# A change to a kernel

A Trainium2 kernel in Tile for eight cores. Each change is traced through the code before it is run; then its result is given, and at the end why.

## The inputs

From the reference program:

~~~python
kernel_name = 'mk_xattn_ffn_d1_seqx_r4_360664'
~~~

The reference program's inputs, by name, type and shape, before any split over the cores:

~~~text
x: bfloat16 [4, 512, 512]
ctx_1024: bfloat16 [4, 512, 256]
L0_xattn_Wq: bfloat16 [512, 512]
L0_xattn_bq: bfloat16 [512]
L0_xattn_Wk: bfloat16 [256, 512]
L0_xattn_bk: bfloat16 [512]
L0_xattn_Wv: bfloat16 [256, 512]
L0_xattn_bv: bfloat16 [512]
L0_xattn_Wkv_dca: bfloat16 [256, 1024]
L0_xattn_bkv_dca: bfloat16 [1024]
L0_xattn_qn_w: bfloat16 [32]
L0_xattn_qn_b: bfloat16 [32]
L0_xattn_kn_w: bfloat16 [32]
L0_xattn_kn_b: bfloat16 [32]
L0_xattn_kn_dca_w: bfloat16 [32]
L0_xattn_kn_dca_b: bfloat16 [32]
L0_xattn_Wo: bfloat16 [512, 512]
L0_xattn_bo: bfloat16 [512]
L0_ffn_Wr: bfloat16 [512, 7]
L0_ffn_br: bfloat16 [7]
L0_ffn_gate_bias: bfloat16 [7]
L0_ffn_Wup: bfloat16 [7, 512, 512]
L0_ffn_bup: bfloat16 [7, 512]
L0_ffn_Wgate: bfloat16 [7, 512, 512]
L0_ffn_bgate: bfloat16 [7, 512]
L0_ffn_Wdown: bfloat16 [7, 512, 512]
L0_ffn_bdown: bfloat16 [7, 512]
L0_ffn_Wsu: bfloat16 [512, 512]
L0_ffn_bsu: bfloat16 [512]
L0_ffn_Wsg: bfloat16 [512, 512]
L0_ffn_bsg: bfloat16 [512]
L0_ffn_Wsd: bfloat16 [512, 512]
L0_ffn_bsd: bfloat16 [512]
~~~

## The kernel

This version passes the check below. Lines that stand in the diff are not repeated here, as marked.

~~~python
import numpy as np
import ml_dtypes
import concourse.bass as bass
from concourse.libnrt import PhysicalAddress, TRN2_NUM_CORES_PER_NODE, get_dma_mask_from_physical, logical_to_physical_core_id
import concourse.tile as tile
from concourse import mybir
BF = mybir.dt.bfloat16
F32 = mybir.dt.float32
AF = mybir.ActivationFunctionType
OP = mybir.AluOpType
AX = mybir.AxisListType
C_ID, C_CEN, C_B, C_EARLY, C_TRI, C_ONE, C_IOTA, C_MASK, C_END = 0, 128, 256, 320, 320, 448, 576, 704, 706
def input_shard_spec():
    return {
        "x": (("core_a", "core_b"), "hbm", None),
        "ctx_1024": (("core_a", "core_b"), None, None),
    }
def _consts():
    p = np.arange(128)
    t = np.zeros((128, C_END), np.float32)
    t[:, C_ID:C_ID + 128] = np.eye(128)
    same = (p[:, None] // 32) == (p[None, :] // 32)
# ... lines 23 to 29 stand in the diff
    t[:, C_MASK] = p < 112
    t[:, C_MASK + 1] = p >= 112
    e = np.zeros((16, 512), np.float32)
    for g in range(4):
        for m in range(128):
            e[4 * g + m // 32, g * 128 + m] = 1.0
    return t.astype(ml_dtypes.bfloat16), e.astype(ml_dtypes.bfloat16)
def kernel(tc, ins, outs):
    nc = tc.nc
    out = outs[0]
    cst_np, exp_np = _consts()
    cst_d = nc.inline_tensor(cst_np, name="cst_tab")
    exp_d = nc.inline_tensor(exp_np, name="exp_tab")
    W = {k: _ap(ins["L0_xattn_" + k]) for k in ("Wq", "bq", "Wk", "bk", "Wv", "bv", "Wkv_dca", "bkv_dca",
                                          "qn_w", "qn_b", "kn_w", "kn_dca_w", "Wo", "bo")}
    F = {k: _ap(ins["L0_ffn_" + k]) for k in ("Wr", "br", "gate_bias", "Wup", "bup", "Wgate", "bgate", "Wdown",
                                         "bdown", "Wsu", "bsu", "Wsg", "bsg", "Wsd", "bsd")}
    with (
        tc.sbuf_pool(name="wts", bufs=1) as wp,
        tc.sbuf_pool(name="acts", bufs=1) as ap,
        tc.sbuf_pool(name="work", bufs=3) as kp,
        tc.psum_pool(name="ps", bufs=1) as pp,
    ):
        pre = tc.sbuf_pool(name="pre", bufs=1)
        pq = pre.__enter__()
        def big(dt=F32):
            return pp.tile([128, 2, 512], dt, name="big", tag="big", bufs=2)
        def one(shape=(128, 512), dt=F32):
            return pp.tile(list(shape), dt, name="one", tag="one", bufs=4)
        nc.scalar.preload_act_table_set("natural_log_exp_and_others")
        wz = pq.tile([128, 512], BF, name="wz")
        nc.vector.memset(wz[:], 0.0)
        wps = one()
# ... lines 63 to 129 stand in the diff
        ones = cst2[:, C_ONE - C_EARLY:C_ONE - C_EARLY + 128]
        iota = cst2[:, C_IOTA - C_EARLY:C_IOTA - C_EARLY + 128]
        cmask = cst2[:, C_MASK - C_EARLY:C_MASK - C_EARLY + 2]
# ... lines 133 to 217 stand in the diff
        lnv = ap.tile([16, 768], F32, name="lnv")
        rstd = ap.tile([16, 768], BF, name="rstd")
        nc.scalar.activation(out=lnv[:, 0:512], in_=stk[0:16, :], func=AF.Ln, bias=eps[0:16, 1:2])
# ... lines 221 to 240 stand in the diff
        for t in range(5):
            ps = one()
            for k in range(2):
                if t < 4:
                    lhs = yt[:, k, t * 128:(t + 1) * 128] if t < 3 else ym3[:, k, :]
                    nc.tensor.matmul(ps[:], lhs, wkv_h[:, k, :, 1, :], start=(k == 0), stop=(k == 1))
# ... lines 247 to 268 stand in the diff
                for kt in range(4):
                    for j in range(2):
                        b = 32 * (2 * pr + j)
# ... lines 272 to 365 stand in the diff
                    nc.tensor.matmul(pu[:, i, :], wu[e][:, k, i * 128:(i + 1) * 128], xg[:, k, n0:n0 + nt],
# ... lines 367 to 392 stand in the diff
            selp = fp.tile([128, 2, 128], BF, name="selp")
            for t in range(2):
                nc.vector.tensor_scalar(out=sel[:, t, :], in0=iota, scalar1=posm[:, t, e - 1:e], scalar2=None,
                                        op0=OP.is_equal)
                nc.vector.tensor_scalar(out=selp[:, t, :], in0=iota, scalar1=posm[:, t, e - 1:e],
                                        scalar2=prob[:, t, e - 1:e], op0=OP.is_equal, op1=OP.mult)
            px = big()
            for k in range(4):
                for t in range(2):
                    nc.tensor.matmul(px[:, 0, k * 128:(k + 1) * 128], xn2[:, t, k * 128:(k + 1) * 128], sel[:, t, :],
                                     start=(t == 0), stop=(t == 1))
            xg = fp.tile([128, 4, 128], BF, name="xg")
            nc.scalar.copy(out=xg[:].rearrange("p k n -> p (k n)"), in_=px[:, 0, :])
            for t in range(2):
                nc.tensor.matmul(px[:, 1, t * 128:(t + 1) * 128], selp[:, t, :], ident, start=True, stop=True)
# ... lines 408 to 414 stand in the diff
            cs = slice(c * 256, (c + 1) * 256)
            acc = one((128, 2, 256))
            for t in range(2):
                nc.tensor.matmul(acc[:, t, :], probT[:, t * 128:(t + 1) * 128], bd[:, cs], start=(t == 0), stop=False,
                                 skip_group_check=True)
                for k in range(4):
                    nc.tensor.matmul(acc[:, t, :], gs[:, k, t * 128:(t + 1) * 128], wdn[0][:, k, cs], start=False,
                                     stop=False, skip_group_check=True)
            for e0 in range(1, 8, 2):
                es = [e for e in (e0, e0 + 1) if e < 8]
                pe = big()
                for i, e in enumerate(es):
                    for k in range(4):
                        nc.tensor.matmul(pe[:, 0, i * 256:(i + 1) * 256], gTs[e][:, k, :], wdn[e][:, k, cs],
                                         start=(k == 0), stop=(k == 3))
                eo = fp.tile([128, 512], BF, name="eo")
                n = 256 * len(es)
                if e0 % 4 == 1:
                    nc.scalar.copy(out=eo[:, 0:n], in_=pe[:, 0, 0:n])
                else:
                    nc.vector.tensor_copy(out=eo[:, 0:n], in_=pe[:, 0, 0:n])
                for i, e in enumerate(es):
                    for t in range(2):
                        nc.tensor.matmul(acc[:, t, :], selTs[e][:, t, :], eo[:, i * 256:(i + 1) * 256], start=False,
                                         stop=(e == 7), skip_group_check=True)
            nc.vector.tensor_tensor(out=mine[c][:], in0=acc[:], in1=x1[:, :, cs], op=OP.add)
        every = [fp.tile([128, 7, 512], BF, name=f"every{c}", bufs=1) for c in range(2)]
        for c in range(2):
            nc.gpsimd.memset(every[c][:], 0.0)
        with tc.collective(replica_groups=[list(range(8))], shared_outs=[e[:] for e in every], sems=2) as cc:
            for arm in tc.SwitchCoreId([mybir.EngineType.Pool]):
                rank, root, masks = routes(arm)
                if not rank:
                    cc.wait_entry_barrier(synchronizes=[])
                for c in range(2):
                    if rank:
                        cc.remote_dma(every[c][:, rank - 1, :], mine[c][:].rearrange("p t d -> p (t d)"),
                                      remote_sem=cc.sems[c], pid=root, routing_id=arm.pa.rid,
                                      dma_engine_mask=masks[rank])
                    else:
                        cc.wait_inc(cc.sems[c], sum(bin(m).count("1") for m in masks[1:]), acquire=[every[c][:]])
        orow = out.rearrange("b (hb t p) d -> p (b hb) t d", hb=2, t=2)
        for c in range(2):
            cs = slice(c * 256, (c + 1) * 256)
            nc.sync.dma_start(out=orow[:, 0, :, cs], in_=mine[c][:])
            nc.sync.dma_start(out=orow[:, 1:8, :, cs], in_=every[c][:].rearrange("p r (t d) -> p r t d", t=2))
        ffn.__exit__(None, None, None)
def routes(arm):
    phys = [logical_to_physical_core_id(lg, arm.node_id_4, trn_type="TRN2") for lg in range(TRN2_NUM_CORES_PER_NODE)]
    first = arm.logical - arm.logical % 8
    masks = [get_dma_mask_from_physical(phys[first + r], phys[first]) for r in range(8)]
    return arm.logical % 8, PhysicalAddress.from_phys(phys[first]).pnc, masks
def dep(tc, later, earlier, sync):
    tc.add_manual_dep(later.ins, earlier.ins.name,
                      mybir.DependencyInfo(mybir.DependencyClass.Sync if sync else mybir.DependencyClass.NoSync,
                                           mybir.DependencyReason.DATA), reason="order")
def x_rows(x):
    return x[0].rearrange("(t p) d -> p t d", p=128)
def _ap(h):
    return h[tuple(slice(None) for _ in h.shape)]
~~~

## The check

Each version is built for the chip and then run in the instruction-level simulator with its race detector on. The run must end, and the outputs must be finite and agree with the reference within bounds. A version can fail by a data race, a semaphore race, a deadlock, NaN or inf, wrong values, a read of memory that it has not written, or a refusal by the build. The simulator fills memory that was never written with NaN and refuses most reads of bytes that still belong to an earlier tile. Tile gives a tile its slot at its first write; tiles of one tag take their slots in the order in which the code first writes them, while other ready work may be reordered; a deadlock over slots is found when the kernel is built.

## Change 1, to the kernel above

~~~diff
--- before.py
+++ after.py
@@ -23,7 +23,7 @@
     t[:, C_CEN:C_CEN + 128] = np.eye(128) - same / 32.0
     t[:, C_TRI:C_TRI + 128] = p[:, None] <= p[None, :]
     t[:, C_ONE:C_ONE + 128] = 1.0
-    t[:, C_IOTA:C_IOTA + 128] = p[None, :]
+    t[:, C_IOTA:C_IOTA + 128] = p[None, :] + 1
     for g in range(4):
         for h in range(16):
             t[:, C_B + g * 16 + h] = ((p // 32 + 4 * g) == h) / 32.0
@@ -63,67 +63,77 @@
         for _ in range(10):
             nc.tensor.matmul(wps[:], wz[:, 0:128], wz[:], start=True, stop=True)
         x_sb = pq.tile([128, 2, 512], BF, name="x_sb")
-        nc.sync.dma_start(out=x_sb[:], in_=x_rows(ins["x"]))
+        y_sb = pq.tile([128, 4, 256], BF, name="y_sb")
         cst = wp.tile([128, C_EARLY], BF, name="cst")
-        nc.scalar.dma_start(out=cst[:], in_=cst_d[:, 0:C_EARLY])
-        y_sb = pq.tile([128, 4, 256], BF, name="y_sb")
-        nc.sync.dma_start(out=y_sb[:], in_=ins["ctx_1024"][0].rearrange("(k p) d -> p k d", p=128))
+        cst2 = wp.tile([128, C_END - C_EARLY], BF, name="cst2")
         wkv = wp.tile([128, 2, 1024], BF, name="wkv")
-        nc.scalar.dma_start(out=wkv[:, :, 0:512], in_=W["Wk"].rearrange("(k p) d -> p k d", p=128))
-        rows = wp.tile([24, 128], BF, name="rows")
-        for i, b in ((4, "bk"), (8, "bv")):
-            v = W[b].rearrange("(g hh two d) -> two g hh d", g=2, hh=4, two=2)
-            for two in range(2):
-                nc.gpsimd.dma_start(
-                    out=rows[i + 2 * two:i + 2 * two + 2, :].rearrange("g (hh d) -> g hh d", hh=4), in_=v[two])
-        nc.sync.dma_start(out=wkv[:, :, 512:1024], in_=W["Wv"].rearrange("(k p) d -> p k d", p=128))
         wd = wp.tile([128, 2, 1024], BF, name="wd")
-        nc.scalar.dma_start(out=wd[:, :, 0:512], in_=W["Wkv_dca"][:, 0:512].rearrange("(k p) d -> p k d", p=128))
         wq = wp.tile([128, 4, 512], BF, name="wq")
-        nc.sync.dma_start(out=wq[:], in_=W["Wq"].rearrange("(k p) d -> p k d", p=128))
-        nc.gpsimd.dma_start(out=rows[12:20, :], in_=W["bkv_dca"].rearrange("(g p) -> g p", p=128))
+        wo = wp.tile([128, 4, 512], BF, name="wo")
+        etab = wp.tile([16, 512], BF, name="etab")
+        vrow = wp.tile([16, 3, 32], BF, name="vrow")
+        rows = wp.tile([16, 128], BF, name="rows")
+        rows2 = wp.tile([9, 128], BF, name="rows2")
+        frows = wp.tile([64, 128], BF, name="frows")
+        bd = wp.tile([8, 512], BF, name="bd")
+        bo_row = wp.tile([1, 512], BF, name="bo_row")
+        wr = wp.tile([128, 4, 16], BF, name="wr")
+        rbr = wp.tile([2, 16], BF, name="rbr")
+        kt = lambda a: a.rearrange("(k p) d -> p k d", p=128)
+        bk_v = W["bk"].rearrange("(g hh two d) -> two g hh d", g=2, hh=4, two=2)
+        bv_v = W["bv"].rearrange("(g hh two d) -> two g hh d", g=2, hh=4, two=2)
+        nc.vector.memset(wr[:], 0.0)
+        nc.vector.memset(rbr[:], 0.0)
+        nc.vector.memset(rbr[0:1, 15:16], -3.0e38)
+        big_loads = []
+        def load(eng, out_ap, in_ap, behind=3):
+            d = eng.dma_start(out=out_ap, in_=in_ap)
+            if len(big_loads) >= behind:
+                dep(tc, d, big_loads[-behind], True)
+            big_loads.append(d)
+        load(nc.sync, y_sb[:], kt(ins["ctx_1024"][0]), 9)
+        load(nc.scalar, cst[:], cst_d[:, 0:C_EARLY], 9)
+        load(nc.sync, x_sb[:], x_rows(ins["x"]), 9)
+        for i in range(2):
+            nc.gpsimd.dma_start(out=rows[4 + 2 * i:6 + 2 * i, :].rearrange("g (hh d) -> g hh d", hh=4),
+                                in_=(bk_v, bv_v)[0][i] if i == 0 else bv_v[0])
+        nc.gpsimd.dma_start(out=rows[8:12, :], in_=W["bkv_dca"][0:512].rearrange("(g p) -> g p", p=128))
         nc.gpsimd.dma_start(out=rows[0:4, :], in_=W["bq"].rearrange("(g p) -> g p", p=128))
-        for i, b in ((20, "qn_w"), (21, "qn_b"), (22, "kn_w"), (23, "kn_dca_w")):
-            eng = nc.gpsimd if i < 22 else nc.sync
-            eng.dma_start(out=rows[i:i + 1, :].rearrange("a (r d) -> a r d", r=4),
-                          in_=W[b].unsqueeze(0).unsqueeze(0).to_broadcast([1, 4, 32]))
-        etab = wp.tile([16, 512], BF, name="etab")
+        load(nc.scalar, wkv[:, :, 0:512], kt(W["Wk"]), 9)
+        load(nc.sync, wkv[:, :, 512:1024], kt(W["Wv"]), 9)
+        load(nc.scalar, wd[:, :, 0:512], kt(W["Wkv_dca"][:, 0:512]), 9)
+        load(nc.sync, wq[:], kt(W["Wq"]), 4)
         nc.gpsimd.dma_start(out=etab[:], in_=exp_d[:, :])
-        nc.sync.dma_start(out=wd[:, :, 512:1024], in_=W["Wkv_dca"][:, 512:1024].rearrange("(k p) d -> p k d", p=128))
-        wo = wp.tile([128, 4, 512], BF, name="wo")
-        nc.sync.dma_start(out=wo[:], in_=W["Wo"].rearrange("(k p) d -> p k d", p=128))
-        cst2 = wp.tile([128, C_END - C_EARLY], BF, name="cst2")
-        nc.sync.dma_start(out=cst2[:], in_=cst_d[:, C_EARLY:C_END])
-        bo_bc = wp.tile([128, 512], BF, name="bo_bc")
-        nc.gpsimd.dma_start(out=bo_bc[:], in_=W["bo"].unsqueeze(0).to_broadcast([128, 512]))
-        rb = wp.tile([128, 16], BF, name="rb")
-        nc.gpsimd.dma_start(out=rb[:, 0:7], in_=F["br"].unsqueeze(0).to_broadcast([128, 7]))
-        nc.gpsimd.dma_start(out=rb[:, 8:15], in_=F["gate_bias"].unsqueeze(0).to_broadcast([128, 7]))
-        wr = wp.tile([128, 4, 8], BF, name="wr")
+        for i, b in enumerate(("kn_w", "kn_dca_w", "qn_w")):
+            nc.gpsimd.dma_start(out=vrow[:, i, :], in_=W[b].unsqueeze(0).to_broadcast([16, 32]))
+        nc.gpsimd.dma_start(out=rows2[8:9, :].rearrange("a (r d) -> a r d", r=4),
+                            in_=W["qn_b"].unsqueeze(0).unsqueeze(0).to_broadcast([1, 4, 32]))
+        load(nc.sync, wd[:, :, 512:1024], kt(W["Wkv_dca"][:, 512:1024]), 4)
+        load(nc.sync, cst2[:], cst_d[:, C_EARLY:C_END], 4)
+        load(nc.sync, wo[:], kt(W["Wo"]), 4)
+        for i, v in enumerate((bk_v, bv_v)):
+            nc.gpsimd.dma_start(out=rows2[2 * i:2 * i + 2, :].rearrange("g (hh d) -> g hh d", hh=4), in_=v[1])
+        nc.gpsimd.dma_start(out=rows2[4:8, :], in_=W["bkv_dca"][512:1024].rearrange("(g p) -> g p", p=128))
+        nc.gpsimd.dma_start(out=bo_row[:], in_=W["bo"].unsqueeze(0))
         nc.gpsimd.dma_start(out=wr[:, :, 0:7], in_=F["Wr"].rearrange("(k p) e -> p k e", p=128))
-        frows = wp.tile([64, 128], BF, name="frows")
+        for o, b in ((0, "br"), (8, "br")):
+            nc.gpsimd.dma_start(out=rbr[0:1, o:o + 7], in_=F[b].unsqueeze(0))
+        nc.gpsimd.dma_start(out=rbr[1:2, 8:15], in_=F["gate_bias"].unsqueeze(0))
         nc.gpsimd.dma_start(out=frows[0:28, :], in_=F["bup"].rearrange("e (g p) -> (e g) p", p=128))
         nc.gpsimd.dma_start(out=frows[28:32, :], in_=F["bsu"].rearrange("(g p) -> g p", p=128))
         nc.gpsimd.dma_start(out=frows[32:60, :], in_=F["bgate"].rearrange("e (g p) -> (e g) p", p=128))
         nc.gpsimd.dma_start(out=frows[60:64, :], in_=F["bsg"].rearrange("(g p) -> g p", p=128))
-        bd = wp.tile([8, 512], BF, name="bd")
         nc.gpsimd.dma_start(out=bd[0:7, :], in_=F["bdown"][:, :])
         nc.gpsimd.dma_start(out=bd[7:8, :], in_=F["bsd"].unsqueeze(0))
         wu, wg, wdn = [], [], []
         names = [("Wsu", "Wsg", "Wsd", None)] + [("Wup", "Wgate", "Wdown", e) for e in range(7)]
-        loads = []
         for cols in ((0, 1), (2,)):
             for nms in names:
                 e = nms[3]
                 for j in cols:
-                    lst = (wu, wg, wdn)[j]
                     t = wp.tile([128, 4, 512], BF, name=f"{nms[j]}{e}")
-                    src = F[nms[j]] if e is None else F[nms[j]][e]
-                    d = nc.sync.dma_start(out=t[:], in_=src.rearrange("(k p) d -> p k d", p=128))
-                    if len(loads) >= 2:
-                        dep(tc, d, loads[-2], True)
-                    loads.append(d)
-                    lst.append(t)
+                    load(nc.sync, t[:], kt(F[nms[j]] if e is None else F[nms[j]][e]))
+                    (wu, wg, wdn)[j].append(t)
         ident = cst[:, C_ID:C_ID + 128]
         cen = cst[:, C_CEN:C_CEN + 128]
         tri = cst2[:, C_TRI - C_EARLY:C_TRI - C_EARLY + 128]
@@ -133,85 +143,90 @@
         eps = wp.tile([128, 2], F32, name="eps")
         nc.vector.memset(eps[:, 0:1], 1e-5)
         nc.vector.memset(eps[:, 1:2], 1e-6)
+        ym3 = ap.tile([128, 2, 128], BF, name="ym3")
+        yd3 = ap.tile([128, 2, 128], BF, name="yd3")
+        nc.vector.memset(ym3[:], 0.0)
+        nc.vector.memset(yd3[:], 0.0)
+        prob = ap.tile([128, 2, 8], F32, name="prob")
+        pb = ap.tile([128, 2, 8], BF, name="pb")
+        nc.vector.memset(prob[:], 1.0)
+        nc.vector.memset(pb[:], 1.0)
+        v012 = ap.tile([128, 3, 16, 33], BF, name="v012")
+        v3 = ap.tile([128, 16, 66], BF, name="v3")
+        nc.vector.memset(v012[:, :, :, 32:33], 1.0)
         def ln_stats(src, eps_ap, out2):
             st = kp.tile([128, 6], F32, name="st")
             nc.vector.bn_stats(out=st[:], in_=src)
             nc.vector.bn_aggr(out=out2[:, 0:2], in_=st[:])
             nc.scalar.activation(out=out2[:, 2:3], in_=out2[:, 1:2], func=AF.Ln, bias=eps_ap)
             return nc.scalar.activation(out=out2[:, 3:4], in_=out2[:, 2:3], func=AF.Exp, scale=-0.5)
+        yt = ap.tile([128, 2, 512], BF, name="yt")
+        for k in range(2):
+            ps = one((128, 512), BF)
+            for t in range(4):
+                nc.tensor.transpose(ps[:, t * 128:(t + 1) * 128], y_sb[:, t, k * 128:(k + 1) * 128], ident)
+            nc.scalar.copy(out=yt[:, k, :], in_=ps[:])
         xnt = ap.tile([128, 4, 256], BF, name="xnt")
         for t in range(2):
             s4 = kp.tile([128, 4], F32, name="s4")
             ln_stats(x_sb[:, t, :], eps[:, 0:1], s4)
             xn = kp.tile([128, 512], BF, name="xn")
-            nc.vector.tensor_scalar(out=xn[:], in0=x_sb[:, t, :], scalar1=s4[:, 0:1], scalar2=s4[:, 3:4],
-                                    op0=OP.subtract, op1=OP.mult)
+            ap_ins = nc.vector.tensor_scalar(out=xn[:], in0=x_sb[:, t, :], scalar1=s4[:, 0:1], scalar2=s4[:, 3:4],
+                                             op0=OP.subtract, op1=OP.mult)
             ps = one((128, 4, 128), BF)
             for k in range(4):
                 nc.tensor.transpose(ps[:, k, :], xn[:, k * 128:(k + 1) * 128], ident)
-            if t == 0:
-                nc.vector.tensor_copy(out=xnt[:, :, t * 128:(t + 1) * 128], in_=ps[:])
-            else:
-                nc.scalar.copy(out=xnt[:, :, t * 128:(t + 1) * 128], in_=ps[:])
-        yt = ap.tile([128, 2, 512], BF, name="yt")
-        ym3 = ap.tile([128, 2, 128], BF, name="ym3")
-        yd3 = ap.tile([128, 2, 128], BF, name="yd3")
-        nc.gpsimd.memset(ym3[:], 0.0)
-        nc.gpsimd.memset(yd3[:], 0.0)
-        for k in range(2):
-            ps = one((128, 512), BF)
-            for t in range(4):
-                nc.tensor.transpose(ps[:, t * 128:(t + 1) * 128], y_sb[:, t, k * 128:(k + 1) * 128], ident)
-            if k == 0:
-                nc.scalar.copy(out=yt[:, k, :], in_=ps[:])
-            else:
-                nc.vector.tensor_copy(out=yt[:, k, :], in_=ps[:])
-        nc.gpsimd.tensor_copy(out=ym3[:, :, 0:112], in_=yt[:, :, 384:496])
-        nc.gpsimd.tensor_copy(out=yd3[:, :, 112:128], in_=yt[:, :, 496:512])
-        xb = ap.tile([128, 2, 512], F32, name="xb")
-        xb_ins = [nc.gpsimd.tensor_add(out=xb[:, t, :], in0=x_sb[:, t, :], in1=bo_bc[:]) for t in range(2)]
-        rt = wp.tile([128, 24], F32, name="rt")
-        ps = one((128, 24), BF)
-        nc.tensor.transpose(ps[:], rows[:], ident[0:24, 0:24])
+            nc.vector.tensor_copy(out=xnt[:, :, t * 128:(t + 1) * 128], in_=ps[:])
+        rt = wp.tile([128, 16], F32, name="rt")
+        ps = one((128, 16), BF)
+        nc.tensor.transpose(ps[:], rows[:], ident[0:16, 0:16])
         nc.vector.tensor_copy(out=rt[:], in_=ps[:])
-        bk_m = [rt[:, i:i + 1] for i in (4, 5, 8, 9)]
-        bvt = wp.tile([128, 4], F32, name="bvt")
-        nc.gpsimd.tensor_add(out=bvt[:, 0:2], in0=rt[:, 6:8], in1=rt[:, 16:18])
-        nc.gpsimd.tensor_add(out=bvt[:, 2:4], in0=rt[:, 10:12], in1=rt[:, 18:20])
+        bk_m = [rt[:, 4 + g:5 + g] for g in range(4)]
         wkv_h = wkv[:].rearrange("p k (h two d) -> p k h two d", two=2, d=32)
         wk = wp.tile([128, 2, 512], BF, name="wk")
-        for half in range(2):
-            nc.vector.tensor_copy(
-                out=wk[:, :, half * 256:(half + 1) * 256].rearrange("p k (h d) -> p k h d", d=32),
-                in_=wkv_h[:, :, half * 8:(half + 1) * 8, 0, :])
-        raw = [pq.tile([128, 768], BF, name=f"raw{g}") for g in range(4)]
+        with tc.issue_after(ap_ins.ins):
+            for half in range(2):
+                nc.vector.tensor_copy(
+                    out=wk[:, :, half * 256:(half + 1) * 256].rearrange("p k (h d) -> p k h d", d=32),
+                    in_=wkv_h[:, :, half * 8:(half + 1) * 8, 0, :])
+        et3 = wp.tile([16, 3, 512], BF, name="et3")
+        for i in range(3):
+            nc.gpsimd.tensor_mul(out=et3[:, i, :].rearrange("p (h d) -> p h d", d=32),
+                                 in0=etab[:].rearrange("p (h d) -> p h d", d=32),
+                                 in1=vrow[:, i, :].unsqueeze(1).to_broadcast([16, 16, 32]))
+        raw = pq.tile([128, 4, 768], BF, name="raw")
         cw = [pq.tile([128, 768], BF, name=f"cw{g}") for g in range(4)]
         sq = [pq.tile([128, 768], BF, name=f"sq{g}") for g in range(4)]
         qk = [ap.tile([128, 768], BF, name=f"qk{g}") for g in range(4)]
-        stk = one()
-        stq = one((128, 256))
+        psd = one((128, 4, 16))
+        for g in range(4):
+            for k in range(2):
+                nc.tensor.matmul(psd[:, g, :], wd[:, k, g * 128:(g + 1) * 128], yt[:, k, 496:512],
+                                 start=(k == 0), stop=(k == 1))
+        nc.vector.tensor_tensor(out=raw[:, :, 496:512], in0=psd[:],
+                                in1=rt[:, 8:12].unsqueeze(2).to_broadcast([128, 4, 16]), op=OP.add)
         for g in range(4):
             sl = slice(g * 128, (g + 1) * 128)
             ps = one()
             for k in range(2):
                 nc.tensor.matmul(ps[:, 0:496], wk[:, k, sl], yt[:, k, 0:496], start=(k == 0), stop=(k == 1))
-            for k in range(2):
-                nc.tensor.matmul(ps[:, 496:512], wd[:, k, sl], yt[:, k, 496:512], start=(k == 0), stop=(k == 1))
-            nc.scalar.activation(out=raw[g][:, 0:496], in_=ps[:, 0:496], func=AF.Identity, bias=bk_m[g])
-            nc.vector.tensor_scalar(out=raw[g][:, 496:512], in0=ps[:, 496:512], scalar1=rt[:, 12 + g:13 + g],
-                                    scalar2=None, op0=OP.add)
+            nc.scalar.activation(out=raw[:, g, 0:496], in_=ps[:, 0:496], func=AF.Identity, bias=bk_m[g])
             ps = one((128, 256))
             for k in range(4):
                 nc.tensor.matmul(ps[:], wq[:, k, sl], xnt[:, k, :], start=(k == 0), stop=(k == 3))
-            nc.vector.tensor_scalar(out=raw[g][:, 512:768], in0=ps[:], scalar1=rt[:, g:g + 1], scalar2=None,
-                                    op0=OP.add)
+            nc.scalar.activation(out=raw[:, g, 512:768], in_=ps[:], func=AF.Identity, bias=rt[:, g:g + 1])
+        stk = one()
+        stq = one((128, 256))
+        for g in range(4):
             psc = big()
-            nc.tensor.matmul(psc[:, 0, :], cen, raw[g][:, 0:512], start=True, stop=True)
-            nc.tensor.matmul(psc[:, 1, 0:256], cen, raw[g][:, 512:768], start=True, stop=True)
-            nc.scalar.copy(out=cw[g][:, 0:512], in_=psc[:, 0, :])
-            nc.vector.tensor_copy(out=cw[g][:, 512:768], in_=psc[:, 1, 0:256])
-            nc.gpsimd.tensor_mul(out=sq[g][:, 0:512], in0=cw[g][:, 0:512], in1=cw[g][:, 0:512])
-            nc.vector.tensor_mul(out=sq[g][:, 512:768], in0=cw[g][:, 512:768], in1=cw[g][:, 512:768])
+            psf = psc[:].rearrange("p a b -> p (a b)")
+            nc.tensor.matmul(psc[:, 0, :], cen, raw[:, g, 0:512], start=True, stop=True)
+            nc.tensor.matmul(psc[:, 1, 0:256], cen, raw[:, g, 512:768], start=True, stop=True)
+            if g % 2:
+                nc.scalar.copy(out=cw[g][:], in_=psf[:, 0:768])
+            else:
+                nc.vector.tensor_copy(out=cw[g][:], in_=psf[:, 0:768])
+            nc.vector.tensor_mul(out=sq[g][:], in0=cw[g][:], in1=cw[g][:])
             bsel = cst[:, C_B + g * 16:C_B + (g + 1) * 16]
             nc.tensor.matmul(stk[0:16, :], bsel, sq[g][:, 0:512], start=(g == 0), stop=(g == 3))
             nc.tensor.matmul(stq[0:16, :], bsel, sq[g][:, 512:768], start=(g == 0), stop=(g == 3))
@@ -221,20 +236,25 @@
         nc.scalar.activation(out=rstd[:, 0:512], in_=lnv[:, 0:512], func=AF.Exp, scale=-0.5)
         nc.scalar.activation(out=lnv[:, 512:768], in_=stq[0:16, :], func=AF.Ln, bias=eps[0:16, 1:2])
         nc.scalar.activation(out=rstd[:, 512:768], in_=lnv[:, 512:768], func=AF.Exp, scale=-0.5)
+        rt2 = wp.tile([128, 9], F32, name="rt2")
+        ps = one((128, 9), BF)
+        nc.tensor.transpose(ps[:], rows2[:], ident[0:9, 0:9])
+        nc.vector.tensor_copy(out=rt2[:], in_=ps[:])
+        bvt = wp.tile([128, 4], F32, name="bvt")
+        nc.gpsimd.tensor_add(out=bvt[:], in0=rt2[:, 0:4], in1=rt2[:, 4:8])
+        nc.gpsimd.tensor_copy(out=wr[:, :, 8:15], in_=wr[:, :, 0:7])
         def expand(g):
             sl = slice(g * 128, (g + 1) * 128)
             psc = big()
-            nc.tensor.matmul(psc[:, 0, :], etab[:, sl], rstd[:, 0:512], start=True, stop=True)
-            nc.tensor.matmul(psc[:, 1, 0:256], etab[:, sl], rstd[:, 512:768], start=True, stop=True)
             psf = psc[:].rearrange("p a b -> p (a b)")
-            for lo, hi, w in ((0, 496, 22), (496, 512, 23), (512, 768, 20)):
-                nc.vector.scalar_tensor_tensor(out=qk[g][:, lo:hi], in0=psf[:, lo:hi], scalar=rt[:, w:w + 1],
-                                               in1=cw[g][:, lo:hi], op0=OP.mult, op1=OP.mult)
-            nc.vector.tensor_scalar(out=qk[g][:, 512:768], in0=qk[g][:, 512:768], scalar1=rt[:, 21:22], scalar2=None,
+            nc.tensor.matmul(psf[:, 0:496], et3[:, 0, sl], rstd[:, 0:496], start=True, stop=True)
+            nc.tensor.matmul(psf[:, 496:512], et3[:, 1, sl], rstd[:, 496:512], start=True, stop=True)
+            nc.tensor.matmul(psf[:, 512:768], et3[:, 2, sl], rstd[:, 512:768], start=True, stop=True)
+            nc.vector.tensor_mul(out=qk[g][:], in0=psf[:, 0:768], in1=cw[g][:])
+            nc.vector.tensor_scalar(out=qk[g][:, 512:768], in0=qk[g][:, 512:768], scalar1=rt2[:, 8:9], scalar2=None,
                                     op0=OP.add)
-        v012 = ap.tile([128, 3, 16, 33], BF, name="v012")
-        v3 = ap.tile([128, 16, 66], BF, name="v3")
-        nc.gpsimd.memset(v012[:, :, :, 32:33], 1.0)
+        nc.gpsimd.tensor_copy(out=ym3[:, :, 0:112], in_=yt[:, :, 384:496])
+        nc.gpsimd.tensor_copy(out=yd3[:, :, 112:128], in_=yt[:, :, 496:512])
         nc.gpsimd.tensor_copy(out=v3[:, :, 32:33], in_=cmask[:, 0:1].unsqueeze(1).to_broadcast([128, 16, 1]))
         nc.gpsimd.tensor_copy(out=v3[:, :, 65:66], in_=cmask[:, 1:2].unsqueeze(1).to_broadcast([128, 16, 1]))
         expand(0)
@@ -247,22 +267,22 @@
                 else:
                     nc.tensor.matmul(ps[:], yd3[:, k, :], wd[:, k, 512:1024], start=(k == 0), stop=(k == 1))
             dst = v012[:, t, :, 0:32] if t < 3 else (v3[:, :, 0:32] if t == 3 else v3[:, :, 33:65])
-            src = ps[:].rearrange("p (h d) -> p h d", d=32)
-            nc.vector.tensor_copy(out=dst, in_=src)
+            nc.vector.tensor_copy(out=dst, in_=ps[:].rearrange("p (h d) -> p h d", d=32))
         for g in range(1, 4):
             expand(g)
         x1 = ap.tile([128, 2, 512], F32, name="x1")
         xn2 = ap.tile([128, 2, 512], BF, name="xn2")
         xt2 = ap.tile([128, 4, 256], BF, name="xt2")
         mask = ap.tile([128, 2, 8], BF, name="mask")
-        prob = ap.tile([128, 2, 8], F32, name="prob")
         probT = ap.tile([8, 256], BF, name="probT")
         posm = ap.tile([128, 2, 8], F32, name="posm")
         lall = ap.tile([128, 2, 4, 8], F32, name="lall")
-        rl = ap.tile([128, 2, 4, 8], F32, name="rl")
-        tms = {}
+        ctxt = ap.tile([128, 2, 4, 128], BF, name="ctxt")
+        pos, tms, pas = {}, {}, {}
         def attend(t, g):
-            po = one((128, 4, 66))
+            po = one((128, 392))
+            pos[t, g] = po
+            pov = po[:, 0:264].rearrange("p (h m d) -> p h m d", h=4, m=2)
             for pr in range(2):
                 s = big()
                 pt = kp.tile([128, 2, 512], BF, name="pt")
@@ -272,94 +292,75 @@
                         nc.tensor.matmul(s[:, j, kt * 128:(kt + 1) * 128],
                                          qk[g][b:b + 32, kt * 128:(kt + 1) * 128],
                                          qk[g][b:b + 32, 512 + t * 128:512 + (t + 1) * 128], start=True, stop=True)
-                last = nc.scalar.activation(out=pt[:], in_=s[:], func=AF.Exp, scale=float(32 ** -0.5))
+                nc.scalar.activation(out=pt[:], in_=s[:], func=AF.Exp, scale=float(32 ** -0.5))
                 for j in range(2):
                     hh = 2 * pr + j
                     h = 4 * g + hh
-                    nc.tensor.matmul(po[:, hh, :], pt[:, j, 384:512], v3[:, h, :], start=True, stop=False)
+                    nc.tensor.matmul(po[:, 66 * hh:66 * hh + 66], pt[:, j, 384:512], v3[:, h, :], start=True, stop=False)
                     for kt in range(3):
-                        nc.tensor.matmul(po[:, hh, 0:33], pt[:, j, kt * 128:(kt + 1) * 128], v012[:, kt, h, :],
-                                         start=False, stop=(kt == 2))
-            pov = po[:].rearrange("p h (m d) -> p h m d", m=2)
-            la = lall[:, t, g, :].rearrange("p (h m) -> p h m", m=2)
-            ra = rl[:, t, g, :].rearrange("p (h m) -> p h m", m=2)
-            nc.vector.tensor_copy(out=la.unsqueeze(3), in_=pov[:, :, :, 32:33])
-            nc.vector.reciprocal(out=ra, in_=la)
-            tm = kp.tile([128, 2, 4, 32], BF, name="tm", bufs=8)
+                        nc.tensor.matmul(po[:, 66 * hh:66 * hh + 33], pt[:, j, kt * 128:(kt + 1) * 128],
+                                         v012[:, kt, h, :], start=False, stop=(kt == 2))
+            rl = kp.tile([128, 4, 2], F32, name="rl")
+            nc.vector.reciprocal(out=rl[:].unsqueeze(3), in_=pov[:, :, :, 32:33])
+            tm = kp.tile([128, 2, 4, 32], BF, name="tm")
             nc.vector.tensor_tensor(out=tm[:].rearrange("p m h d -> p h m d"), in0=pov[:, :, :, 0:32],
-                                    in1=ra.unsqueeze(3).to_broadcast([128, 4, 2, 32]), op=OP.mult)
+                                    in1=rl[:].unsqueeze(3).to_broadcast([128, 4, 2, 32]), op=OP.mult)
+            nc.vector.tensor_copy(out=lall[:, t, g, :].rearrange("p (h m) -> p h m", m=2).unsqueeze(3),
+                                  in_=pov[:, :, :, 32:33])
             tms[t, g] = tm
-            return last
-        def after(t):
-            ctxt = ap.tile([128, 4, 128], BF, name=f"ctxt{t}")
-            pct = one((128, 4, 128))
-            for g in range(4):
-                for m in range(2):
-                    nc.tensor.matmul(pct[:, g, :], tms[t, g][:, m].rearrange("p h d -> p (h d)"), ident,
-                                     start=(m == 0), stop=(m == 1))
-            nc.vector.tensor_tensor(out=ctxt[:], in0=pct[:], in1=bvt[:].unsqueeze(2).to_broadcast([128, 4, 128]),
-                                    op=OP.add)
-            pa = one()
-            for g in range(4):
-                nc.tensor.matmul(pa[:], ctxt[:, g, :], wo[:, g, :], start=(g == 0), stop=(g == 3))
-            nc.vector.tensor_add(out=x1[:, t, :], in0=pa[:], in1=xb[:, t, :])
+        def residual(t):
+            pas[t] = one()
+            nc.tensor.matmul(pas[t][:], ident, x_sb[:, t, :], start=True, stop=False)
+            nc.tensor.matmul(pas[t][:], ones[0:1, :], bo_row[:], start=False, stop=False)
+        def project(t, g):
+            po = pos[t, g]
+            for m in range(2):
+                nc.tensor.matmul(po[:, 264:392], tms[t, g][:, m].rearrange("p h d -> p (h d)"), ident,
+                                 start=(m == 0), stop=(m == 1))
+            nc.vector.tensor_scalar(out=ctxt[:, t, g, :], in0=po[:, 264:392], scalar1=bvt[:, g:g + 1], scalar2=None,
+                                    op0=OP.add)
+            nc.tensor.matmul(pas[t][:], ctxt[:, t, g, :], wo[:, g, :], start=False, stop=(g == 3))
+        def norm2(t):
+            pa = pas[t]
             s4 = kp.tile([128, 4], F32, name="s4")
-            ln_stats(x1[:, t, :], eps[:, 0:1], s4)
-            nc.vector.tensor_scalar(out=xn2[:, t, :], in0=x1[:, t, :], scalar1=s4[:, 0:1], scalar2=s4[:, 3:4],
-                                    op0=OP.subtract, op1=OP.mult)
+            ln_stats(pa[:], eps[:, 0:1], s4)
+            for half in range(2):
+                hs = slice(half * 256, (half + 1) * 256)
+                nc.vector.tensor_scalar(out=xn2[:, t, hs], in0=pa[:, hs], scalar1=s4[:, 0:1],
+                                        scalar2=s4[:, 3:4], op0=OP.subtract, op1=OP.mult)
+            nc.scalar.copy(out=x1[:, t, :], in_=pa[:])
             ps = one((128, 4, 128), BF)
             for k in range(4):
                 nc.tensor.transpose(ps[:, k, :], xn2[:, t, k * 128:(k + 1) * 128], ident)
             nc.vector.tensor_copy(out=xt2[:, :, t * 128:(t + 1) * 128], in_=ps[:])
-            pg = one((128, 8))
+        def router(t):
+            pg = one((128, 16))
+            nc.tensor.matmul(pg[:], ones[0:2, :], rbr[:], start=True, stop=False)
             for k in range(4):
-                nc.tensor.matmul(pg[:, 0:7], xt2[:, k, t * 128:(t + 1) * 128], wr[:, k, 0:7], start=(k == 0), stop=(k == 3))
-            gt = kp.tile([128, 8], F32, name="gt")
-            bg = kp.tile([128, 8], F32, name="bg")
+                nc.tensor.matmul(pg[:], xt2[:, k, t * 128:(t + 1) * 128], wr[:, k, :], start=False, stop=(k == 3))
+            gt = kp.tile([128, 16], F32, name="gt")
             m8 = kp.tile([128, 8], F32, name="m8")
             mk = kp.tile([128, 8], F32, name="mk")
             zz = kp.tile([128, 8], F32, name="zz")
-            z8 = kp.tile([128, 8], F32, name="z8")
-            sm = kp.tile([128, 2], F32, name="sm")
-            nc.gpsimd.memset(bg[:], -3.0e38)
-            nc.gpsimd.memset(gt[:], 0.0)
-            nc.vector.tensor_add(out=gt[:, 0:7], in0=pg[:, 0:7], in1=rb[:, 0:7])
-            nc.vector.tensor_add(out=bg[:, 0:7], in0=gt[:, 0:7], in1=rb[:, 8:15])
-            nc.vector.max(out=m8[:], in_=bg[:])
-            nc.vector.tensor_scalar(out=mk[:], in0=bg[:], scalar1=m8[:, 1:2], scalar2=None, op0=OP.is_ge)
-            nc.gpsimd.tensor_copy(out=mask[:, t, :], in_=mk[:])
-            nc.vector.tensor_scalar(out=zz[:], in0=mk[:], scalar1=1.0, scalar2=1e30, op0=OP.subtract, op1=OP.mult)
-            nc.vector.tensor_add(out=zz[:], in0=zz[:], in1=gt[:])
-            nc.vector.max(out=z8[:], in_=zz[:])
-            nc.vector.tensor_scalar(out=z8[:, 7:8], in0=z8[:, 0:1], scalar1=-1.0, scalar2=None, op0=OP.mult)
-            ex = nc.scalar.activation(out=zz[:], in_=zz[:], func=AF.Exp, bias=z8[:, 7:8], accum_out=sm[:, 0:1])
+            sm = kp.tile([128, 3], F32, name="sm")
+            nc.vector.tensor_copy(out=gt[:], in_=pg[:])
+            nc.vector.max(out=m8[:], in_=gt[:, 8:16])
+            nc.vector.tensor_scalar(out=mask[:, t, :], in0=gt[:, 8:16], scalar1=m8[:, 1:2], scalar2=None, op0=OP.is_ge)
+            nc.vector.tensor_scalar(out=mk[:], in0=gt[:, 8:16], scalar1=m8[:, 1:2], scalar2=1.0, op0=OP.is_ge,
+                                    op1=OP.subtract)
+            nc.vector.scalar_tensor_tensor(out=zz[:], in0=mk[:], scalar=1e30, in1=gt[:, 0:8], op0=OP.mult, op1=OP.add)
+            nc.vector.reduce_max(out=sm[:, 2:3], in_=zz[:], axis=AX.X, negate=True)
+            ex = nc.scalar.activation(out=zz[:], in_=zz[:], func=AF.Exp, bias=sm[:, 2:3], accum_out=sm[:, 0:1])
             nc.vector.reciprocal(out=sm[:, 1:2], in_=sm[:, 0:1])
-            nc.vector.tensor_scalar(out=prob[:, t, :], in0=zz[:], scalar1=sm[:, 1:2], scalar2=None, op0=OP.mult)
-            nc.gpsimd.memset(prob[:, t, 7:8], 1.0)
-            pb = kp.tile([128, 8], BF, name="pb")
-            nc.vector.tensor_copy(out=pb[:], in_=prob[:, t, :])
+            nc.vector.tensor_scalar(out=prob[:, t, 0:7], in0=zz[:, 0:7], scalar1=sm[:, 1:2], scalar2=None, op0=OP.mult)
+            nc.gpsimd.tensor_copy(out=pb[:, t, 0:7], in_=prob[:, t, 0:7])
             ps = one((8, 128), BF)
-            nc.tensor.transpose(ps[:], pb[:], ident)
+            nc.tensor.transpose(ps[:], pb[:, t, :], ident)
             nc.vector.tensor_copy(out=probT[:, t * 128:(t + 1) * 128], in_=ps[:])
             return ex
-        for g in range(4):
-            attend(0, g)
-        for g in range(4):
-            attend(1, g)
-        after(0)
-        last_exp = after(1)
-        frt = wp.tile([128, 64], F32, name="frt")
-        ps = one((128, 64), BF)
-        nc.tensor.transpose(ps[:], frows[:], ident[0:64, 0:64])
-        nc.vector.tensor_copy(out=frt[:], in_=ps[:])
-        pre.__exit__(None, None, None)
-        ffn = tc.sbuf_pool(name="ffn", bufs=2, reuse_waits="tile")
-        fp = ffn.__enter__()
-        with tc.issue_after(last_exp.ins):
-            nc.scalar.preload_act_table_set("silu_and_others")
-        def glu(e, xg, n0, nt, gT):
+        def up(e, xg, n0, nt):
             col = 28 if e == 0 else 4 * (e - 1)
-            u = fp.tile([128, 4, nt], BF, name=f"u{nt}")
+            u = kp.tile([128, 4, nt], BF, name="u")
             pu = one((128, 4, nt))
             for i in range(4):
                 for k in range(4):
@@ -367,26 +368,60 @@
                                      start=(k == 0), stop=(k == 3))
             nc.vector.tensor_tensor(out=u[:], in0=pu[:],
                                     in1=frt[:, col:col + 4].unsqueeze(2).to_broadcast([128, 4, nt]), op=OP.add)
-            sl = fp.tile([128, 4, nt], BF, name=f"sl{nt}")
+            return u
+        def gate(e, u, gT):
+            col = 32 + (28 if e == 0 else 4 * (e - 1))
+            nt = u.shape[2]
+            sl = kp.tile([128, 4, nt], BF, name="sl")
             ph = one((128, 4, nt))
             for i in range(4):
                 for k in range(4):
                     nc.tensor.matmul(ph[:, i, :], wg[e][:, k, i * 128:(i + 1) * 128], u[:, k, :],
                                      start=(k == 0), stop=(k == 3))
-            for i in range(4):
-                c = 32 + col + i
-                with tc.issue_after(last_exp.ins):
-                    nc.scalar.activation(out=sl[:, i, :], in_=ph[:, i, :], func=AF.Silu, bias=frt[:, c:c + 1])
+            with tc.issue_after(last_exp.ins):
+                for i in range(4):
+                    nc.scalar.activation(out=sl[:, i, :], in_=ph[:, i, :], func=AF.Silu, bias=frt[:, col + i:col + i + 1])
             nc.vector.tensor_mul(out=gT, in0=sl[:], in1=u[:])
+        attend(0, 0)
+        attend(0, 1)
+        residual(0)
+        project(0, 0)
+        attend(0, 2)
+        project(0, 1)
+        attend(0, 3)
+        project(0, 2)
+        frt = wp.tile([128, 64], F32, name="frt")
+        ps = one((128, 64), BF)
+        nc.tensor.transpose(ps[:], frows[:], ident[0:64, 0:64])
+        nc.vector.tensor_copy(out=frt[:], in_=ps[:])
+        attend(1, 0)
+        project(0, 3)
+        norm2(0)
+        attend(1, 1)
+        residual(1)
+        project(1, 0)
+        router(0)
+        attend(1, 2)
+        project(1, 1)
+        u0 = up(0, xt2, 0, 128)
+        attend(1, 3)
+        project(1, 2)
+        project(1, 3)
+        norm2(1)
+        last_exp = router(1)
+        with tc.issue_after(last_exp.ins):
+            nc.scalar.preload_act_table_set("silu_and_others")
         gs = ap.tile([128, 4, 256], BF, name="gs")
-        for t in range(2):
-            glu(0, xt2[:], t * 128, 128, gs[:, :, t * 128:(t + 1) * 128])
+        gate(0, u0, gs[:, :, 0:128])
+        gate(0, up(0, xt2, 128, 128), gs[:, :, 128:256])
+        pre.__exit__(None, None, None)
+        ffn = tc.sbuf_pool(name="ffn", bufs=2, reuse_waits="tile")
+        fp = ffn.__enter__()
         pcs = one((128, 2, 8))
         nc.tensor.matmul(pcs[:, 0, :], tri, mask[:, 0, :], start=True, stop=True)
         nc.tensor.matmul(pcs[:, 1, :], ones, mask[:, 0, :], start=True, stop=False)
         nc.tensor.matmul(pcs[:, 1, :], tri, mask[:, 1, :], start=False, stop=True)
         nc.vector.tensor_tensor(out=posm[:], in0=pcs[:], in1=mask[:], op=OP.mult)
-        nc.vector.tensor_scalar(out=posm[:], in0=posm[:], scalar1=-1.0, scalar2=None, op0=OP.add)
         selTs, gTs = {}, {}
         for e in range(1, 8):
             sel = fp.tile([128, 2, 128], BF, name="sel")
@@ -408,7 +443,7 @@
             selT = fp.tile([128, 2, 128], BF, name=f"selT{e}", bufs=1)
             nc.vector.tensor_copy(out=selT[:].rearrange("p t n -> p (t n)"), in_=px[:, 1, 0:256])
             gT = fp.tile([128, 4, 128], BF, name=f"gT{e}", bufs=1)
-            glu(e, xg[:], 0, 128, gT[:])
+            gate(e, up(e, xg, 0, 128), gT[:])
             selTs[e], gTs[e] = selT, gT
         mine = [ap.tile([128, 2, 256], BF, name=f"mine{c}") for c in range(2)]
         for c in range(2):
~~~

### Trace

1. Inventory of the diff, in order.
 - `_consts`: the iota table becomes 1..128.
 - Loads: a `load` helper with dependencies `behind`. `rows` shrinks to 16 rows. New `rows2` [9,128], `vrow`, `bo_row`, `rbr`; `wr` widens to 16 columns; `bo_bc` and `rb` go.
 - Early memsets of `ym3`, `yd3`, `prob`, `pb`, `v012`; y is transposed before x; `wk` copies sit in `issue_after`.
 - `et3` folds norm weights into the expansion table. `raw` becomes one tile; `psd` takes the dca columns.
 - `rt2`, `bvt`, and the `wr` copy into columns 8:15; `expand` uses three matmuls.
 - `attend`/`after` become `attend`, `residual`, `project`, `norm2`, `router`; `po` is [128,392]; `tm` drops from 8 buffers to 3.
 - `glu` splits into `up` and `gate`, with `u`/`sl` in `kp`; `ffn` opens later. The `posm - 1` goes.

2. Does the iota shift match the removed subtraction? `tri`/`ones` give an inclusive count, so `posm` is 1..n for a chosen row and 0 otherwise. Iota is 1..128, so 0 matches nothing and rank 1 matches column 0, as -1 and 0 did before. 128 is exact in bf16. Equivalent.

3. Bias rows. Before, `bk_m` took rows 4,5,8,9 (bk two=0, bv two=0). Now i=0 loads `bk_v[0]` into rows 4:6 and i=1 loads `bv_v[0]` into 6:8, so `rt[:, 4+g]` is the same list. Rows 0:4 are bq and 8:12 the first half of `bkv_dca`: all 16 written. `rows2` has 0:2 bk[1], 2:4 bv[1], 4:8 dca 512:1024, 8 `qn_b`: all 9 written. `bvt = rt2[0:4]+rt2[4:8]` pairs bk[1] with dca groups 4,5 and bv[1] with 6,7, as before.

4. Is a transpose with 9 bf16 outputs legal? The Trainium skill's PSUM page says such a transpose writes 2-byte slots in pairs and an odd count zeroes the half-word after the last element. Here that is column 9 of a tile padded to its own bank; the copy reads columns 0:9 only. Elements 0..8 start on an aligned word and land properly.

5. Load dependencies. Six loads with `behind=9` get no edge. `wq` (length 6, behind 4) waits on x; `wd` second half on Wk; later ones on earlier list members. Every edge points backward, so no cycle. `kt` as lambda is used only in the load section; the `for kt` loops are local to `attend`.

6. `et3`: out[m,n] = sum over p of etab[p,128g+m]·w[m%32]·rstd[p,n], the old product of expansion and weight. Index 0 `kn_w` covers 0:496, 1 `kn_dca_w` 496:512, 2 `qn_w` 512:768, the order of the `vrow` loads. The first two matmuls share bank 0, each start and stop; the second start clears bits, not data. 512:768 is in bank 1. The multiply has one PSUM input. `psd`'s four groups are likewise closed one by one.

7. `po` is 392·4 = 1568 bytes, one bank. Head hh has 66hh..66hh+66: 0, 66, 132, 198 to 264. Each head's group closes at kt=2 before the next start. `project` starts columns 264:392; does that damage the heads? Their sums are final, only bits are cleared, and `tm` must already have been computed. The `lall` copy of the same bank precedes `project` in code, and Tile serializes two engines on one bank within a tensor.

8. Could the open group in `pas[t]` lose its partial sum? It starts with `ident` times `x_sb`, adds `bo_row`, then four `project` matmuls with start=False, stop at g=3. It fills a whole bank (512 fp32) of its own, so no other tile's start reaches it. Values are x + bo + projection, the old `x1`.

9. Slots of `one` (4). Writes: po00, po01, pas0; project(0,0) frees po00; po02; project(0,1) frees po01; po03; project(0,2) frees po02; frt's ps; po10 with pas0 and po03 still live. project(0,3) frees po03; norm2's ps beside pas0 and po10. Then po11, pas1 (pas0 freed by norm2), project(1,0) frees po10, pg and ps beside po11, pas1; po12; pu beside pas1, po12; po13. At most four live, each new tile needing only earlier frees. At the head, `stk`, `stq` leave two slots for others, and `rt2`'s ps fits. `tm` has at most two live against 3 buffers.

10. Router. `rbr` row 0 is br twice with -3e38 at 15, row 1 is gate bias at 8:15, zeros by memset. `ones[0:2]` sums both rows, so columns 0:7 are logits and 8:15 biased ones; column 7 is 0 and 15 is -3e38, finite in bf16. `wr` columns 7 and 15 are zero by memset, 8:15 copied. `mk` is 0 or -1; `zz = mk·1e30 + gt`; column 7 becomes -1e30 and exp gives 0. The negated maximum is the bias, as the old z8[7]. Column 7 of `prob` and `pb` stays 1.0 from memset, giving `bd` row 7 weight 1 as before.

11. `norm2` reads PSUM in fp32 with VectorE and ScalarE, both allowed. GpSimd operands (`bvt`, `wr`, `pb`, `et3`, `ym3`) are all SBUF. `x_sb` is last read in residual(1), before `pre.__exit__`.

12. `gate` uses `last_exp`, set by `router(1)` before its first call; the only earlier call is `up`, which needs `frt`, written after attend(0,3). Its Silu ops wait behind an Exp whose inputs never need `ph`, so no cycle.

13. Space, per partition in the ffn phase: wp about 125,800; ap 36,450; kp 17,630; ffn 31,230 (every 14,336, gT 7,168, selT 3,584, the rest 6,144). Sum about 211,110, perhaps 230 more with padding, against about 208 KiB. The old layout sums to about 212,360 (xb 4,096, tm 4,096, u and sl in ffn 4,096, against new et3 3,072 and kp u/sl 6,144), so the new one is smaller and fits.

14. No fault remains. The riskiest new access is `project` reusing `po`'s bank while head columns may still be read; the operand `tms[t, g]` and bank-level dependencies close it. The odd transpose and the tight space leave some doubt. The forecast is a pass.

Verdict before the run: it passes the check (chance of passing: 82 in 100).

### Result

The version produced NaN or inf.

~~~text
concourse.bass_interp.WorkerFailure: Worker process crashed during simulation: 1 (exit code 1), 2 (exit code 1), 3 (exit code 1), 4 (exit code 1), 5 (exit code 1), 6 (exit code 1), 7 (exit code 1), 8 (exit code 1)
Worker 1 raised bass_rust.NonfiniteError: one_281 has 512 nan elements, 25%
(The other workers' errors are in this exception's `raised`, and on stderr.)
~~~

## Trying a fix

The message reports 512 NaN, a quarter, in a PSUM tile of tag `one`; it does not say which tile. A quarter is the share of columns that `router` selects, two of eight, and its `ps` of `pb` has this tag. The likely source is `reduce_max(..., negate=True)`. If it negates before the maximum, the bias becomes +1e30 from the -1e30 columns. By arithmetic, Exp then gives inf in the two selected columns and 1 elsewhere, the sum is inf, its reciprocal 0, and inf times 0 is NaN in two of eight columns of `prob`. Step 10 took the bias for the old `z8[7]`. A repair must supply minus the maximum. The earlier `max` followed by a multiply by -1 does so; `m8` is free by then. No other printed line uses `negate`.

~~~diff
--- before.py
+++ after.py
@@ -350,5 +350,6 @@
                                     op1=OP.subtract)
             nc.vector.scalar_tensor_tensor(out=zz[:], in0=mk[:], scalar=1e30, in1=gt[:, 0:8], op0=OP.mult, op1=OP.add)
-            nc.vector.reduce_max(out=sm[:, 2:3], in_=zz[:], axis=AX.X, negate=True)
+            nc.vector.max(out=m8[:], in_=zz[:])
+            nc.vector.tensor_scalar(out=sm[:, 2:3], in0=m8[:, 0:1], scalar1=-1.0, scalar2=None, op0=OP.mult)
             ex = nc.scalar.activation(out=zz[:], in_=zz[:], func=AF.Exp, bias=sm[:, 2:3], accum_out=sm[:, 0:1])
             nc.vector.reciprocal(out=sm[:, 1:2], in_=sm[:, 0:1])
~~~

The bias is again minus the largest masked logit, so every exponent is at most zero, the sum lies between one and eight, and `prob` stays finite. `m8` is rewritten only after both comparisons have read it, which Tile orders. No tile or byte is added. The risk is that the NaN starts elsewhere, since the message names no line and the reading of `negate` is inferred. Chance of passing: 58 in 100.

The patched version produced NaN or inf.

~~~text
concourse.bass_interp.WorkerFailure: Worker process crashed during simulation: 1 (exit code 1), 2 (exit code 1), 3 (exit code 1), 4 (exit code 1), 5 (exit code 1), 6 (exit code 1), 7 (exit code 1), 8 (exit code 1)
Worker 1 raised bass_rust.NonfiniteError: one_281 has 512 nan elements, 25%
(The other workers' errors are in this exception's `raised`, and on stderr.)
~~~

### A second try, on top of the first

The run shows that the first try's cause was wrong: the message is unchanged. The new maximum stands though it cured nothing. The tile of 2048 elements is likely `ps = one((128, 16), BF)`, the transpose of `rows`. `rows` has 16 partitions, but its loads fill only 4:6 and 6:8 (bk and bv), 8:12 (the first half of `bkv_dca`) and 0:4 (bq). Rows 12 to 15 are never written, so step 3's count of 16 was false. Transposed, they are four columns of 128 NaN, 512 of 2048, a quarter. The line that set it off is `rows = wp.tile([16, 128], ...)`. Nothing reads `rt` past column 11, so a repair has to shrink the table, its transpose and `rt` to 12; a filler would serve no reader. `rows2` and `frows` are filled completely.

~~~diff
--- before.py
+++ after.py
@@ -73,5 +73,5 @@
         etab = wp.tile([16, 512], BF, name="etab")
         vrow = wp.tile([16, 3, 32], BF, name="vrow")
-        rows = wp.tile([16, 128], BF, name="rows")
+        rows = wp.tile([12, 128], BF, name="rows")
         rows2 = wp.tile([9, 128], BF, name="rows2")
         frows = wp.tile([64, 128], BF, name="frows")
@@ -178,7 +178,7 @@
                 nc.tensor.transpose(ps[:, k, :], xn[:, k * 128:(k + 1) * 128], ident)
             nc.vector.tensor_copy(out=xnt[:, :, t * 128:(t + 1) * 128], in_=ps[:])
-        rt = wp.tile([128, 16], F32, name="rt")
-        ps = one((128, 16), BF)
-        nc.tensor.transpose(ps[:], rows[:], ident[0:16, 0:16])
+        rt = wp.tile([128, 12], F32, name="rt")
+        ps = one((128, 12), BF)
+        nc.tensor.transpose(ps[:], rows[:], ident[0:12, 0:12])
         nc.vector.tensor_copy(out=rt[:], in_=ps[:])
         bk_m = [rt[:, 4 + g:5 + g] for g in range(4)]
~~~

All 12 rows now have a load, so the transpose reads only written bytes. `rt[:, 0:4]`, the four `bk_m` columns 4 to 7 and `rt[:, 8:12]` keep their places, the count stays even, and no space is added. The NaN arose near the start, so what the simulator runs after it is still untried: the 9-column transpose and the shared bank in `project` could each hold a second fault. Chance of passing: 82 in 100.

The patched version passed the check.

The pass bears out the 12-row cause. The same message after the first try shows that the NaN did not come from the negated maximum; that form is not shown faulty, nor the first patch's `max` shown needed. The patch cures the fault and gives up only the single-instruction `reduce_max`, which could be put back. The first try's "The message ... does not say which tile" is false: it names `one_281`, though not the line. The second try's "a repair has to shrink the table" is too strong: a memset of the whole of `rows` ahead of its loads would also have given every row a writer. The patched version was not run on a chip.

## Why change 1 failed

The rule is the checker's: a non-finite value that is read on the way can fail the run, and memory that was never written holds NaN. A transpose of a whole tile reads each of its rows, used or not.

Before the change `rows` had 24 rows and its loads reached all of them, so `ident[0:24, 0:24]` met written bytes only. The reported 25% also shows no spread into the other columns in the simulator.

On a chip likely only the checker objects, since the four stray columns of `rt` are never read (not run).

The trace in hindsight. Step 3 went wrong. It lists the row ranges correctly and then states "all 16 written"; the tile's height was taken for the extent of the loads. Setting the last end, 12, beside `[16, 128]` and `ident[0:16, 0:16]` would have shown the gap.

The sibling claim for `rows2` holds: its ranges end at 8:9 and the tile has 9 rows.

Step 4 examined the odd transpose of `rows2`, where nothing failed, and no step set the rows that the transpose of `rows` reads beside the rows that the loads write. "No fault remains" in step 14 rested on that miscount. The first try looked for arithmetic that makes a NaN before asking which input bytes had no writer. It also matched the share alone: its `ps` of `pb` has 8 × 128 = 1024 elements, of which 512 would be a half. Both numbers of the message together would have excluded it.

To carry over. When a change regroups the loads of a packed tile that is later read whole, take the union of the loaded row ranges and compare it with the tile's height and with the extent of the transpose that reads it. Rows whose results nobody uses still fail a checker that stops at NaN on the way.
